# A change to a kernel

A Trainium2 kernel in raw Bass. Each change is traced through the code before it is run; then its result is given, and at the end why.

## The inputs

From the reference program:

~~~python
kernel_name = 'mk_adj_resnorm_d1_adj_r2_6542ea'
_drawn_inputs = setup_inputs
def setup_inputs(seed: int=0):
    np.random.seed(seed)
    _w = jnp.asarray
    def _rec_inputs():
        import jax
        import jax.numpy as jnp
        _gk = jax.random.key(seed)
        x = -8.776e-05 + 1 * jax.random.normal(jax.random.fold_in(_gk, 1), (10000, 128), jnp.float32)
        _a = jax.random.bernoulli(jax.random.fold_in(_gk, 2), 0.0002, (10000, 10000))
        _a = jnp.logical_or(_a, jnp.eye(10000, dtype=bool))
        _af = _a.astype(jnp.float32)
        _af = _af * jax.random.uniform(jax.random.fold_in(_gk, 3), (10000, 10000), jnp.float32, 0.05, 1)
        adj = _af
        return (x, adj)
    x, adj = _rec_inputs()
    def _L0_gnn_setup():
        import jax, jax.numpy as jnp
        import numpy as np
        N_USER = 10000
        N_ITEM = 10000
        HID = 128
        key = jax.random.key(seed)
        k1, k2, k3, k4, k5, k6, k7 = jax.random.split(key, 7)
        scale = 1.0 / np.sqrt(HID)
        return {'user_feat': jax.random.normal(k1, (N_USER, HID), dtype=jnp.float32), 'item_feat': jax.random.normal(k2, (N_ITEM, HID), dtype=jnp.float32), 'adj': jax.random.uniform(k3, (N_USER, N_ITEM), dtype=jnp.float32), 'W_item': jax.random.uniform(k4, (HID, HID), dtype=jnp.float32, minval=-scale, maxval=scale), 'b_item': jax.random.uniform(k5, (HID,), dtype=jnp.float32, minval=-scale, maxval=scale), 'W_user': jax.random.uniform(k6, (HID, HID), dtype=jnp.float32, minval=-scale, maxval=scale), 'b_user': jax.random.uniform(k7, (HID,), dtype=jnp.float32, minval=-scale, maxval=scale)}
    _L0_gnn_all = _L0_gnn_setup()
    _L0_gnn_in = {k: v for k, v in _L0_gnn_all.items() if k in ('item_feat', 'W_item', 'b_item', 'W_user', 'b_user')}
    del _L0_gnn_all
    return {'x': x, 'adj': adj, 'L0_gnn_item_feat': _L0_gnn_in['item_feat'], 'L0_gnn_W_item': _L0_gnn_in['W_item'], 'L0_gnn_b_item': _L0_gnn_in['b_item'], 'L0_gnn_W_user': _L0_gnn_in['W_user'], 'L0_gnn_b_user': _L0_gnn_in['b_user']}
def setup_inputs(seed=0):
    import zlib
    import numpy as np
    out = dict(_drawn_inputs(seed))
    spreads = {}
    factors = {}
    for name, (base, spread) in spreads.items():
        noise = np.random.default_rng([zlib.crc32(name.encode()), seed]).standard_normal(out[name].shape)
        drawn = base * np.exp(spread * noise) if base else spread * noise
        out[name] = jnp.asarray(drawn.astype(out[name].dtype))
    for name, factor in factors.items():
        out[name] = (out[name] * factor).astype(out[name].dtype)
    return out
~~~

## The kernel

This version passes the check below. Lines that stand in the diff are not repeated here, as marked.

~~~python
from contextlib import ExitStack
import numpy as np
import concourse.bass as bass
from concourse import mybir
from concourse.alu_op_type import AluOpType as ALU
F32 = mybir.dt.float32
F32R = mybir.dt.float32r
ACT = mybir.ActivationFunctionType
USERS, ITEMS, HID, P = 10000, 10000, 128, 128
EPS = 1e-5
GROUPS = 5
GROUP_USERS = USERS // GROUPS
BANK = 512
BANKS = -(-GROUP_USERS // BANK)
WIDTH = [min(BANK, GROUP_USERS - n * BANK) for n in range(BANKS)]
FULL_TILES = ITEMS // P
TAIL = ITEMS - FULL_TILES * P
TAIL_ROWS = 3 * TAIL
# ... lines 19 to 27 stand in the diff
FIRST_GROUP = 0
FIRST_BATCH = 0
assert STEPS % SLOTS == 0 and TAIL_STEP // SLOTS == BLOCKS - 1
BATCH = BANK // HID
H_BATCHES = -(-H_TILES // BATCH)
CHUNK = 4 * BATCH
CHUNKS = -(-H_TILES // CHUNK)
# ... lines 35 to 45 stand in the diff
        def sb(name, shape, dtype=F32):
            return ctx.enter_context(nc.sbuf_tensor(name, shape, dtype))
        def sem(name):
            return ctx.enter_context(nc.semaphore(name))
        raw = sb("raw", [P, SLOTS, GROUP_USERS])
        hi = sb("hi", [P, SLOTS, GROUP_USERS], F32R)
        lo = sb("lo", [P, SLOTS, GROUP_USERS], F32R)
        h_hi = sb("h_hi", [P, H_TILES + 1, HID], F32R)
        h_lo = sb("h_lo", [P, H_TILES + 1, HID], F32R)
        h_tail = sb("h_tail", [TAIL_ROWS, HID], F32R)
        h_sum = sb("h_sum", [P, BATCH * HID])
        res = sb("res", [P, GROUP_USERS])
        stage = sb("stage", [P, 2, CHUNK * P])
        relu = stage[:, 0, 0:GROUP_USERS]
        norm = stage[:, 1, 0:SUBS * HID].rearrange("p (s c) -> p s c", c=HID)
        w_item = sb("w_item", [P, HID])
        w_user = sb("w_user", [P, HID])
# ... lines 63 to 81 stand in the diff
        h_lo_ready = sem("h_lo_ready")
        w_hi_ready = sem("w_hi_ready")
        w_lo_ready = sem("w_lo_ready")
# ... lines 85 to 90 stand in the diff
        y_ready = sem("y_ready")
# ... lines 92 to 140 stand in the diff
            with sp.Fori(4 * (CHUNKS - 2), BLOCKS - 1) as b:
# ... lines 142 to 155 stand in the diff
            pool.dma_start(b_user_col[:, :], b_user).then_inc(biases_loaded, 16)
            pool.memset(ident[:, :], 0.0).then_inc(ident_ready, 1)
            pool.wait_ge(ident_ready, 1)
            pool.affine_select(out=ident[:, :], in_=ident[:, :], compare_op=ALU.not_equal, fill=1.0,
                               base=0, pattern=[[-1, P]], channel_multiplier=1).then_inc(ident_ready, 1)
# ... lines 161 to 187 stand in the diff
                               h_sum[:, 0:tiles * HID], ACT.Copy).then_inc(h_hi_ready, 1)
            def relus(e):
                for n, cols in banks():
# ... lines 191 to 263 stand in the diff
                dve.wait_ge(h_psum_done, q + 1)
                dve.tensor_tensor(h_sum[:, 0:tiles * HID].rearrange("p (t c) -> p t c", c=HID),
                                  aux[:, bank, 0:tiles * HID].rearrange("p (t c) -> p t c", c=HID),
                                  b_item_all[:, :].unsqueeze(1).to_broadcast([P, tiles, HID]),
                                  ALU.add).then_inc(h_sum_ready, 1)
            def subtract_h(q, tiles=BATCH):
                dve.wait_ge(h_hi_ready, q + 1)
                part = (slice(None), bass.ds(q * BATCH, tiles), slice(None))
# ... lines 272 to 306 stand in the diff
                              ALU.subtract).then_inc(w_lo_ready, 1)
            def subtract_block_and_h(b, bank, tiles=BATCH):
                for j in range(SLOTS):
                    if j == 0:
                        add_bias(b + 1, bank, tiles)
                    if j == SLOTS // 2:
                        subtract_h(b + 1, tiles)
                    subtract_step(0, b, j)
            add_bias(FIRST_BATCH, 0)
            subtract_h(FIRST_BATCH)
            with dve.Fori(0, BLOCKS - 2, 2) as b:
                subtract_block_and_h(b, 1)
                subtract_block_and_h(b + 1, 0)
            subtract_block_and_h(BLOCKS - 2, 1, tiles=H_TILES - (H_BATCHES - 1) * BATCH)
            subtract_last_block(0)
            with dve.Fori(1, GROUPS) as g:
# ... lines 323 to 360 stand in the diff
                for t in range(q * BATCH, min((q + 1) * BATCH, H_TILES)):
                    at = (t - chunk * CHUNK) * P
                    done = pe.matmul(aux[:, q % 2, (t % BATCH) * HID:(t % BATCH + 1) * HID],
                                     stage[:, chunk % 2, at:at + P], w_item[:, :], start=True, stop=True)
                done.then_inc(h_psum_done, 1)
# ... lines 366 to 400 stand in the diff
                    for s in range(n * SUBS_PER_BANK, (n + 1) * SUBS_PER_BANK):
                        users, col = SUB_USERS[s], (s % SUBS_PER_BANK) * P
                        done = pe.transpose(aux[0:users, n, col:col + HID], res[:, s * P:s * P + users], ident[:, :])
                    done.then_inc(transposed, 1)
            pe.wait_ge(weights_loaded, 32)
# ... lines 406 to 427 stand in the diff
    from concourse.bass_utils import run_bass_kernel_spmd
    def by_group(a_T):
        rows = a_T.shape[0]
        return np.ascontiguousarray(a_T.reshape(rows, GROUPS, GROUP_USERS).transpose(1, 0, 2)).reshape(
            GROUPS * rows, GROUP_USERS)
    adj_T = np.asarray(adj).T
    tail = adj_T[FULL_TILES * P:]
    item_T = np.zeros((HID, H_TILES * P), np.asarray(L0_gnn_item_feat).dtype)
    item_T[:, :ITEMS] = np.asarray(L0_gnn_item_feat).T
    arrays = {
        "adj_T": by_group(np.concatenate([adj_T, tail, tail])),
        "x_T": by_group(np.ascontiguousarray(np.asarray(x).T)),
        "item_T": item_T,
        "w_item_T": np.ascontiguousarray(np.asarray(L0_gnn_W_item).T),
        "w_user_T": np.ascontiguousarray(np.asarray(L0_gnn_W_user).T),
        "b_item": np.asarray(L0_gnn_b_item),
        "b_user": np.asarray(L0_gnn_b_user).reshape(HID, 1),
    }
    nc = bacc.Bacc("TRN2", target_bir_lowering=False, num_devices=1)
    ins = [nc.dram_tensor(name, a.shape, mybir.dt.from_np(a.dtype), kind="ExternalInput").ap()
           for name, a in arrays.items()]
    out = nc.dram_tensor("out", (USERS, HID), F32, kind="ExternalOutput").ap()
    build(nc, *ins, out)
    result = run_bass_kernel_spmd(nc, [arrays], core_ids=[0])
    return result.results[0]["out"]
~~~

## The check

Each version is built for the chip and then run in the instruction-level simulator with its race detector on. The run must end, and the outputs must be finite and agree with the reference within bounds. A version can fail by a data race, a semaphore race, a deadlock, NaN or inf, wrong values, a read of memory that it has not written, or a refusal by the build. The simulator fills memory that was never written with NaN and refuses most reads of bytes that still belong to an earlier tile.

## Change 1, to the kernel above

~~~diff
--- before.py
+++ after.py
@@ -19,9 +19,10 @@
 LO_ROW = 2 * TAIL
 H_TILES = FULL_TILES + 1
 GROUP_ROWS = FULL_TILES * P + TAIL_ROWS
-TAIL_STEP, X_STEP = FULL_TILES, FULL_TILES + 1
+X_STEP, TAIL_STEP = FULL_TILES, FULL_TILES + 1
 STEPS = FULL_TILES + 2
-COUNTED = STEPS - 1
+SPLIT = STEPS - 1
+MULTIPLIED = STEPS - 2
 SLOTS = 4
 BLOCKS = STEPS // SLOTS
 GROUP_START = 0
@@ -35,11 +36,14 @@
 SUBS = -(-GROUP_USERS // P)
 SUB_USERS = [min(P, GROUP_USERS - s * P) for s in range(SUBS)]
 SUBS_PER_BANK = BANK // P
+HALF_BANKS = BANKS // 2
+HALF_SUBS = SUBS // 2
 STATS_BLOCKS = (2, 3)
-MERGE_BLOCK, VAR_BLOCK, RSTD_BLOCK, SHIFT_BLOCK = 4, 5, 6, 7
+MERGE_BLOCKS = (4, 5)
+RSTD_BLOCKS = (6, 7)
 NORM_BLOCKS = (8, 9)
+WOVEN = 10
 STORE_BLOCK = 11
-WOVEN = 10
 def build(nc, adj_T, x_T, item_T, w_item_T, w_user_T, b_item, b_user, out):
     ctx = ExitStack()
     with ctx:
@@ -63,19 +67,23 @@
         b_item_all = sb("b_item_all", [P, HID])
         b_user_col = sb("b_user_col", [HID, 1])
         ident = sb("ident", [P, P])
+        eps_col = sb("eps_col", [P, 1])
         stats = sb("stats", [P, SUBS, 6])
         moments = sb("moments", [P, SUBS, 2])
         std = sb("std", [P, SUBS])
+        guess = sb("guess", [P, SUBS])
+        check = sb("check", [P, SUBS])
         rstd = sb("rstd", [P, SUBS])
         shift = sb("shift", [P, SUBS])
         acc = ctx.enter_context(nc.psum_tensor("acc", [P, BANKS, BANK], F32))
         aux = ctx.enter_context(nc.psum_tensor("aux", [P, BANKS, BANK], F32))
         weights_loaded = sem("weights_loaded")
         biases_loaded = sem("biases_loaded")
+        item_first_loaded = sem("item_first_loaded")
         item_loaded = [sem(f"item_loaded{i}") for i in range(2)]
         raw_loaded = [sem(f"raw_loaded{j}") for j in range(SLOTS)]
         ident_ready = sem("ident_ready")
-        moments_ready = sem("moments_ready")
+        fills_ready = sem("fills_ready")
         h_psum_done = sem("h_psum_done")
         h_sum_ready = sem("h_sum_ready")
         h_hi_ready = sem("h_hi_ready")
@@ -85,6 +93,8 @@
         tail_stacked = sem("tail_stacked")
         hi_ready = sem("hi_ready")
         lo_ready = sem("lo_ready")
+        tail_hi_ready = sem("tail_hi_ready")
+        tail_lo_ready = sem("tail_lo_ready")
         step_done = sem("step_done")
         acc_done = sem("acc_done")
         relu_done = sem("relu_done")
@@ -92,49 +102,62 @@
         transposed = sem("transposed")
         stats_taken = sem("stats_taken")
         merged = sem("merged")
-        var_ready = sem("var_ready")
         std_ready = sem("std_ready")
+        guess_ready = sem("guess_ready")
+        check_ready = sem("check_ready")
         rstd_ready = sem("rstd_ready")
         shift_ready = sem("shift_ready")
         normed = sem("normed")
+        normed_too = sem("normed_too")
         out_stored = sem("out_stored")
         block = ctx.enter_context(nc.Block())
         def banks():
             return [(n, slice(n * BANK, n * BANK + WIDTH[n])) for n in range(BANKS)]
         @block.sync
         def _(sp):
-            def load_items(c):
-                lo_tile, hi_tile = c * CHUNK, min((c + 1) * CHUNK, H_TILES)
-                sp.dma_start(stage[:, c % 2, 0:(hi_tile - lo_tile) * P],
-                             item_T[:, lo_tile * P:hi_tile * P]).then_inc(item_loaded[c % 2], 16)
-            def load_step(g, b, j, rows=P, first=False):
-                if not first:
-                    sp.wait_ge(lo_ready, g * STEPS + b * SLOTS + (j - SLOTS + 1))
+            def load_items(c, skip=0):
+                first, end = c * CHUNK + skip, min((c + 1) * CHUNK, H_TILES)
+                sp.dma_start(stage[:, c % 2, skip * P:(end - c * CHUNK) * P],
+                             item_T[:, first * P:end * P]).then_inc(item_loaded[c % 2], 16)
+            def load(g, b, j):
                 row = g * GROUP_ROWS + b * (SLOTS * P) + j * P
-                sp.dma_start(raw[0:rows, j, :], adj_T[bass.ds(row, rows), :]).then_inc(raw_loaded[j], 16)
-            def load_block(g, b, first=False):
+                sp.dma_start(raw[:, j, :], adj_T[bass.ds(row, P), :]).then_inc(raw_loaded[j], 16)
+            def load_start(g):
+                for j in range(SLOTS - 1):
+                    sp.wait_ge(lo_ready, g * SPLIT + (j - SLOTS + 2))
+                    load(g, GROUP_START, j)
+                sp.wait_ge(tail_lo_ready, g * BANKS)
+                load(g, GROUP_START, SLOTS - 1)
+            def load_block(g, b):
                 for j in range(SLOTS):
-                    load_step(g, b, j, first=first)
+                    sp.wait_ge(lo_ready, g * SPLIT + b * SLOTS + (j - SLOTS + 1))
+                    load(g, b, j)
             def load_last_block(g):
-                b = BLOCKS - 1
                 for j in range(SLOTS - 2):
-                    load_step(g, b, j)
-                load_step(g, b, SLOTS - 2, rows=TAIL_ROWS)
-                sp.wait_ge(lo_ready, g * STEPS + (X_STEP - SLOTS + 1))
-                sp.dma_start(raw[:, SLOTS - 1, :], x_T[bass.ds(g * P, P), :]).then_inc(raw_loaded[SLOTS - 1], 16)
-            def store(e):
-                sp.wait_ge(normed, e + 1)
-                whole = SUBS - 1
-                rows = out[bass.ds(e * GROUP_USERS, whole * P), :].rearrange("(s p) c -> p s c", p=P)
-                sp.dma_start(rows, norm[:, 0:whole, :]).then_inc(out_stored, 16)
-                sp.dma_start(out[bass.ds(e * GROUP_USERS + whole * P, SUB_USERS[whole]), :],
-                             norm[0:SUB_USERS[whole], whole, :]).then_inc(out_stored, 16)
-            load_items(0)
-            load_block(0, 0, first=True)
+                    sp.wait_ge(lo_ready, g * SPLIT + ((BLOCKS - 1) * SLOTS + j - SLOTS + 1))
+                    load(g, BLOCKS - 1, j)
+                sp.wait_ge(lo_ready, g * SPLIT + (X_STEP - SLOTS + 1))
+                sp.dma_start(raw[:, SLOTS - 2, :], x_T[bass.ds(g * P, P), :]).then_inc(raw_loaded[SLOTS - 2], 16)
+                sp.wait_ge(lo_ready, g * SPLIT + (TAIL_STEP - SLOTS + 1))
+                sp.dma_start(raw[0:TAIL_ROWS, SLOTS - 1, :],
+                             adj_T[bass.ds(g * GROUP_ROWS + FULL_TILES * P, TAIL_ROWS), :]
+                             ).then_inc(raw_loaded[SLOTS - 1], 16)
+            def store(e, first, end):
+                whole = min(end, SUBS - 1)
+                rows = out[bass.ds(e * GROUP_USERS + first * P, (whole - first) * P), :]
+                sp.dma_start(rows.rearrange("(s p) c -> p s c", p=P), norm[:, first:whole, :]
+                             ).then_inc(out_stored, 16)
+                if whole < end:
+                    sp.dma_start(out[bass.ds(e * GROUP_USERS + whole * P, SUB_USERS[whole]), :],
+                                 norm[0:SUB_USERS[whole], whole, :]).then_inc(out_stored, 16)
+            sp.dma_start(stage[:, 0, 0:BATCH * P], item_T[:, 0:BATCH * P]).then_inc(item_first_loaded, 16)
+            load(FIRST_GROUP, 0, 0)
+            load_items(0, skip=BATCH)
+            for j in range(1, SLOTS):
+                load(FIRST_GROUP, 0, j)
             load_items(1)
             for c in range(2, CHUNKS):
-                start = 1 if c == 2 else 4 * (c - 2)
-                with sp.Fori(start, 4 * (c - 1)) as b:
+                with sp.Fori(1 if c == 2 else 4 * (c - 2), 4 * (c - 1)) as b:
                     load_block(0, b)
                 sp.wait_ge(h_psum_done, 4 * (c - 1))
                 load_items(c)
@@ -142,14 +165,20 @@
                 load_block(0, b)
             load_last_block(0)
             with sp.Fori(1, GROUPS) as g:
-                with sp.Fori(0, STORE_BLOCK) as b:
+                load_start(g)
+                with sp.Fori(1, STORE_BLOCK) as b:
                     load_block(g, b)
-                store(g - 1)
+                sp.wait_ge(normed, g * 2)
+                store(g - 1, 0, SUBS)
                 with sp.Fori(STORE_BLOCK, BLOCKS - 1) as b:
                     load_block(g, b)
                 load_last_block(g)
-            store(GROUPS - 1)
-            sp.wait_ge(out_stored, 32 * GROUPS)
+            e = GROUPS - 1
+            for half in range(2):
+                sp.wait_ge(normed, e * 2 + half + 1)
+                sp.wait_ge(normed_too, half + 1)
+                store(e, half * HALF_SUBS, (half + 1) * HALF_SUBS)
+            sp.wait_ge(out_stored, 32 * e + 16 * 3)
         @block.gpsimd
         def _(pool):
             pool.dma_start(b_item_all[:, :], b_item.partition_broadcast(P)).then_inc(biases_loaded, 16)
@@ -161,27 +190,32 @@
             pool.wait_ge(h_lo_ready, H_BATCHES)
             for row, part in ((0, h_hi), (TAIL, h_lo), (2 * TAIL, h_hi)):
                 pool.dma_start(h_tail[row:row + TAIL, :], part[0:TAIL, FULL_TILES, :]).then_inc(tail_stacked, 16)
+            def add_residual(e):
+                for n, cols in banks():
+                    pool.wait_ge(relu_done, e * BANKS + n + 1)
+                    pool.tensor_tensor(res[:, cols], relu[:, cols], res[:, cols], ALU.add).then_inc(y_ready, 1)
+            with pool.Fori(0, GROUPS) as e:
+                add_residual(e)
         @block.scalar
         def _(act):
-            def round_step(g, b, j, rows=P, first=False):
+            def round_tile(g, b, j):
                 act.wait_ge(raw_loaded[j], g * (16 * BLOCKS) + b * 16 + 16)
-                if b is not GROUP_START:
-                    act.wait_ge(step_done, g * COUNTED + b * SLOTS + (j - SLOTS + 1))
-                elif not first and j < SLOTS - 1:
-                    act.wait_ge(step_done, g * COUNTED + (j - SLOTS + 2))
-                act.activation(hi[0:rows, j, :], raw[0:rows, j, :], ACT.Copy).then_inc(hi_ready, 1)
-            def round_block(g, b, first=False):
-                for j in range(SLOTS):
-                    round_step(g, b, j, first=first)
+                act.activation(hi[:, j, :], raw[:, j, :], ACT.Copy).then_inc(hi_ready, 1)
+            def round_step(g, b, j):
+                act.wait_ge(step_done, g * MULTIPLIED + b * SLOTS + (j - SLOTS + 1))
+                round_tile(g, b, j)
             def round_last_block(g):
-                b = BLOCKS - 1
                 for j in range(SLOTS - 2):
-                    round_step(g, b, j)
-                round_step(g, b, SLOTS - 2, rows=TAIL_ROWS)
+                    round_step(g, BLOCKS - 1, j)
+                act.wait_ge(step_done, g * MULTIPLIED + (X_STEP - SLOTS + 1))
+                act.wait_ge(raw_loaded[SLOTS - 2], g * (16 * BLOCKS) + 16 * BLOCKS)
+                act.activation(hi[:, SLOTS - 2, :], raw[:, SLOTS - 2, :], ACT.Copy).then_inc(hi_ready, 1)
+                act.activation(res[:, :], raw[:, SLOTS - 2, :], ACT.Copy)
+                act.wait_ge(step_done, g * MULTIPLIED + (TAIL_STEP - SLOTS + 1))
                 act.wait_ge(raw_loaded[SLOTS - 1], g * (16 * BLOCKS) + 16 * BLOCKS)
-                act.wait_ge(step_done, g * COUNTED + (X_STEP - SLOTS + 1))
-                act.activation(res[:, :], raw[:, SLOTS - 1, :], ACT.Copy)
-                round_step(g, b, SLOTS - 1)
+                for n, cols in banks():
+                    act.activation(hi[0:TAIL_ROWS, SLOTS - 1, cols], raw[0:TAIL_ROWS, SLOTS - 1, cols],
+                                   ACT.Copy).then_inc(tail_hi_ready, 1)
             def round_h(q, tiles=BATCH):
                 act.wait_ge(h_sum_ready, q + 1)
                 act.activation(h_hi[:, bass.ds(q * BATCH, tiles), :].rearrange("p t c -> p (t c)"),
@@ -191,73 +225,78 @@
                     act.wait_ge(acc_done, e * BANKS + n + 1)
                     act.activation(relu[:, cols], acc[:, n, 0:WIDTH[n]], ACT.Relu,
                                    bias=b_user_col[:, 0:1]).then_inc(relu_done, 1)
-            def take_root(e):
-                act.wait_ge(var_ready, e + 1)
-                act.activation(std[:, :], rstd[:, :], ACT.Sqrt).then_inc(std_ready, 1)
-            def normalise(e, subs):
-                if subs[0] == 0:
-                    act.wait_ge(shift_ready, e + 1)
-                    act.wait_ge(out_stored, 32 * e)
-                for s in subs:
-                    n, users = s // SUBS_PER_BANK, SUB_USERS[s]
-                    col = (s % SUBS_PER_BANK) * P
+            def take_root(e, half):
+                act.wait_ge(merged, e * 2 + half + 1)
+                subs = slice(half * HALF_SUBS, (half + 1) * HALF_SUBS)
+                act.activation(std[:, subs], moments[:, subs, 1], ACT.Sqrt, bias=eps_col[:, 0:1]
+                               ).then_inc(std_ready, 1)
+            def normalise(e, half, step=1):
+                if half == 0:
+                    act.wait_ge(out_stored, e * 32)
+                act.wait_ge(shift_ready, e * 2 + half + 1)
+                for s in range(half * HALF_SUBS, (half + 1) * HALF_SUBS, step):
+                    n, users, col = s // SUBS_PER_BANK, SUB_USERS[s], (s % SUBS_PER_BANK) * P
                     done = act.activation(norm[0:users, s, :], aux[0:users, n, col:col + HID], ACT.Identity,
                                           bias=shift[0:users, s:s + 1], scale=rstd[0:users, s:s + 1])
-                if s == SUBS - 1:
-                    done.then_inc(normed, 1)
+                done.then_inc(normed, 1)
             act.dma_start(w_item[:, :], w_item_T).then_inc(weights_loaded, 16)
             act.dma_start(w_user[:, :], w_user_T).then_inc(weights_loaded, 16)
             act.preload_act_table(ACT.Sqrt)
             act.wait_ge(weights_loaded, 32)
             act.wait_ge(biases_loaded, 32)
             act.activation(h_hi[:, H_TILES, :], w_user[:, :], ACT.Copy).then_inc(w_hi_ready, 1)
-            def round_block_and_h(b, first=False, tiles=BATCH):
+            def round_block_and_h(b, round_one=round_step, tiles=BATCH):
                 for j in range(SLOTS):
                     if j == SLOTS // 2:
                         round_h(b + 1, tiles)
-                    round_step(0, b, j, first=first)
+                    round_one(0, b, j)
             round_h(0)
-            round_block_and_h(0, first=True)
+            round_block_and_h(0, round_one=round_tile)
             with act.Fori(1, BLOCKS - 2) as b:
                 round_block_and_h(b)
             round_block_and_h(BLOCKS - 2, tiles=H_TILES - (H_BATCHES - 1) * BATCH)
             round_last_block(0)
+            act.wait_ge(fills_ready, 2)
             with act.Fori(1, GROUPS) as g:
                 e = g - 1
-                for b in range(WOVEN):
+                for j in range(SLOTS - 2):
+                    act.wait_ge(step_done, g * MULTIPLIED + (j - SLOTS + 3))
+                    round_tile(g, GROUP_START, j)
+                relus(e)
+                for j in range(SLOTS - 2, SLOTS):
+                    round_tile(g, GROUP_START, j)
+                for b in range(1, WOVEN):
                     for j in range(SLOTS):
-                        if b == 0 and j == SLOTS - 1:
-                            relus(e)
-                        if b == VAR_BLOCK and j == SLOTS // 2:
-                            take_root(e)
+                        if b in MERGE_BLOCKS and j == SLOTS // 2:
+                            take_root(e, MERGE_BLOCKS.index(b))
                         if b in NORM_BLOCKS and j == 0:
-                            half = NORM_BLOCKS.index(b)
-                            normalise(e, range(half * SUBS // 2, (half + 1) * SUBS // 2))
+                            normalise(e, NORM_BLOCKS.index(b))
                         round_step(g, b, j)
                 with act.Fori(WOVEN, BLOCKS - 1) as b:
-                    round_block(g, b)
+                    for j in range(SLOTS):
+                        round_step(g, b, j)
                 round_last_block(g)
-            relus(GROUPS - 1)
-            take_root(GROUPS - 1)
-            normalise(GROUPS - 1, range(SUBS))
+            e = GROUPS - 1
+            relus(e)
+            take_root(e, 0)
+            take_root(e, 1)
+            normalise(e, 0, step=2)
+            normalise(e, 1, step=2)
         @block.vector
         def _(dve):
             def subtract_step(g, b, j):
-                dve.wait_ge(hi_ready, g * STEPS + b * SLOTS + (j + 1))
+                dve.wait_ge(hi_ready, g * SPLIT + b * SLOTS + (j + 1))
                 dve.tensor_tensor(lo[:, j, :], raw[:, j, :], hi[:, j, :].bitcast(F32),
                                   ALU.subtract).then_inc(lo_ready, 1)
-            def subtract_block(g, b):
-                for j in range(SLOTS):
-                    subtract_step(g, b, j)
             def subtract_last_block(g):
-                b = BLOCKS - 1
-                for j in range(SLOTS - 2):
-                    subtract_step(g, b, j)
-                dve.wait_ge(hi_ready, g * STEPS + (TAIL_STEP + 1))
+                for j in range(SLOTS - 1):
+                    subtract_step(g, BLOCKS - 1, j)
                 third = slice(LO_ROW, LO_ROW + TAIL)
-                dve.tensor_tensor(hi[third, SLOTS - 2, :], raw[third, SLOTS - 2, :],
-                                  hi[third, SLOTS - 2, :].bitcast(F32), ALU.subtract).then_inc(lo_ready, 1)
-                subtract_step(g, b, SLOTS - 1)
+                for n, cols in banks():
+                    dve.wait_ge(tail_hi_ready, g * BANKS + n + 1)
+                    dve.tensor_tensor(hi[third, SLOTS - 1, cols], raw[third, SLOTS - 1, cols],
+                                      hi[third, SLOTS - 1, cols].bitcast(F32), ALU.subtract
+                                      ).then_inc(tail_lo_ready, 1)
             def add_bias(q, bank, tiles=BATCH):
                 if q is not FIRST_BATCH:
                     dve.wait_ge(h_lo_ready, q)
@@ -272,35 +311,50 @@
                 dve.tensor_tensor(h_lo[part].rearrange("p t c -> p (t c)"), h_sum[:, 0:tiles * HID],
                                   h_hi[part].rearrange("p t c -> p (t c)").bitcast(F32),
                                   ALU.subtract).then_inc(h_lo_ready, 1)
-            def add_residual(e):
-                for n, cols in banks():
-                    dve.wait_ge(relu_done, e * BANKS + n + 1)
-                    dve.tensor_tensor(res[:, cols], relu[:, cols], res[:, cols], ALU.add).then_inc(y_ready, 1)
-            def take_stats(e, bank_list):
-                for n in bank_list:
+            def take_stats(e, half):
+                for n in range(half * HALF_BANKS, (half + 1) * HALF_BANKS):
                     dve.wait_ge(transposed, e * BANKS + n + 1)
                     for s in range(n * SUBS_PER_BANK, (n + 1) * SUBS_PER_BANK):
                         users, col = SUB_USERS[s], (s % SUBS_PER_BANK) * P
                         done = dve.bn_stats(stats[0:users, s, :], aux[0:users, n, col:col + HID])
                     done.then_inc(stats_taken, 1)
-            def await_stats(e):
-                dve.wait_ge(stats_taken, (e + 1) * BANKS)
-            def merge_stats(e):
-                for s in range(SUBS):
+            def await_stats(e, half):
+                dve.wait_ge(stats_taken, e * BANKS + (half + 1) * HALF_BANKS)
+            def merge_stats(half):
+                for s in range(half * HALF_SUBS, (half + 1) * HALF_SUBS):
                     done = dve.bn_aggr(moments[0:SUB_USERS[s], s, :], stats[0:SUB_USERS[s], s, :])
                 done.then_inc(merged, 1)
-            def guard_variance(e):
-                dve.wait_ge(merged, e + 1)
-                dve.tensor_scalar(rstd[:, :], moments[:, :, 1], EPS, None, ALU.add).then_inc(var_ready, 1)
-            def invert_std(e):
-                dve.wait_ge(std_ready, e + 1)
-                dve.reciprocal(rstd[:, :], std[:, :]).then_inc(rstd_ready, 1)
-            def make_shift(e):
-                dve.wait_ge(rstd_ready, e + 1)
-                dve.scalar_tensor_tensor(out=shift[:, :], in0=moments[:, :, 0], scalar=-1.0, in1=rstd[:, :],
+            def make_scale(e, half, between=lambda i: None):
+                subs, nth = slice(half * HALF_SUBS, (half + 1) * HALF_SUBS), e * 2 + half + 1
+                dve.wait_ge(std_ready, nth)
+                dve.reciprocal(guess[:, subs], std[:, subs]).then_inc(guess_ready, 1)
+                between(0)
+                dve.wait_ge(guess_ready, nth)
+                dve.scalar_tensor_tensor(out=check[:, subs], in0=moments[:, subs, 1], scalar=EPS, in1=guess[:, subs],
+                                         op0=ALU.add, op1=ALU.mult).then_inc(check_ready, 1)
+                dve.wait_ge(check_ready, nth * 3 - 2)
+                dve.tensor_tensor(check[:, subs], check[:, subs], guess[:, subs], ALU.mult).then_inc(check_ready, 1)
+                between(1)
+                dve.wait_ge(check_ready, nth * 3 - 1)
+                dve.tensor_scalar(check[:, subs], check[:, subs], -0.5, 1.5, ALU.mult, ALU.add
+                                  ).then_inc(check_ready, 1)
+                dve.wait_ge(check_ready, nth * 3)
+                dve.tensor_tensor(rstd[:, subs], check[:, subs], guess[:, subs], ALU.mult).then_inc(rstd_ready, 1)
+                between(2)
+                dve.wait_ge(rstd_ready, nth)
+                dve.scalar_tensor_tensor(out=shift[:, subs], in0=moments[:, subs, 0], scalar=-1.0, in1=rstd[:, subs],
                                          op0=ALU.mult, op1=ALU.mult).then_inc(shift_ready, 1)
-            dve.memset(moments[:, :, :], 1.0).then_inc(moments_ready, 1)
-            dve.wait_ge(moments_ready, 1)
+                between(3)
+            def normalise_too(e, half):
+                dve.wait_ge(shift_ready, e * 2 + half + 1)
+                for s in range(half * HALF_SUBS + 1, (half + 1) * HALF_SUBS, 2):
+                    n, users, col = s // SUBS_PER_BANK, SUB_USERS[s], (s % SUBS_PER_BANK) * P
+                    done = dve.tensor_scalar(norm[0:users, s, :], aux[0:users, n, col:col + HID],
+                                             rstd[0:users, s:s + 1], shift[0:users, s:s + 1], ALU.mult, ALU.add)
+                done.then_inc(normed_too, 1)
+            dve.memset(moments[:, :, :], 1.0).then_inc(fills_ready, 1)
+            dve.memset(eps_col[:, :], EPS).then_inc(fills_ready, 1)
+            dve.wait_ge(fills_ready, 2)
             dve.wait_ge(w_hi_ready, 1)
             dve.wait_ge(biases_loaded, 32)
             dve.tensor_tensor(h_lo[:, H_TILES, :], w_user[:, :], h_hi[:, H_TILES, :].bitcast(F32),
@@ -323,38 +377,37 @@
                 e = g - 1
                 for b in range(WOVEN):
                     if b in STATS_BLOCKS:
-                        half = STATS_BLOCKS.index(b)
-                        take_stats(e, range(half * BANKS // 2, (half + 1) * BANKS // 2))
-                    if b == MERGE_BLOCK:
-                        await_stats(e)
-                    if b == VAR_BLOCK:
-                        guard_variance(e)
-                    if b == RSTD_BLOCK:
-                        invert_std(e)
-                    if b == SHIFT_BLOCK:
-                        make_shift(e)
+                        take_stats(e, STATS_BLOCKS.index(b))
+                    if b in MERGE_BLOCKS:
+                        await_stats(e, MERGE_BLOCKS.index(b))
+                        subtract_step(g, b, 0)
+                        merge_stats(MERGE_BLOCKS.index(b))
+                        for j in range(1, SLOTS):
+                            subtract_step(g, b, j)
+                    elif b in RSTD_BLOCKS:
+                        make_scale(e, RSTD_BLOCKS.index(b), between=lambda j: subtract_step(g, b, j))
+                    else:
+                        for j in range(SLOTS):
+                            subtract_step(g, b, j)
+                with dve.Fori(WOVEN, BLOCKS - 1) as b:
                     for j in range(SLOTS):
-                        if b == 0 and j == SLOTS - 1:
-                            add_residual(e)
                         subtract_step(g, b, j)
-                        if b == MERGE_BLOCK and j == 0:
-                            merge_stats(e)
-                with dve.Fori(WOVEN, BLOCKS - 1) as b:
-                    subtract_block(g, b)
                 subtract_last_block(g)
             e = GROUPS - 1
-            add_residual(e)
-            take_stats(e, range(BANKS))
-            await_stats(e)
-            merge_stats(e)
-            guard_variance(e)
-            invert_std(e)
-            make_shift(e)
+            for half in range(2):
+                take_stats(e, half)
+                await_stats(e, half)
+                merge_stats(half)
+                make_scale(e, half)
+            normalise_too(e, 0)
+            normalise_too(e, 1)
         @block.tensor
         def _(pe):
             def multiply_h(q):
                 chunk = q * BATCH // CHUNK
-                if q * BATCH % CHUNK == 0:
+                if q == 0:
+                    pe.wait_ge(item_first_loaded, 16)
+                elif q == 1 or q * BATCH % CHUNK == 0:
                     pe.wait_ge(item_loaded[chunk % 2], 16 * (chunk // 2 + 1))
                 if q >= 2:
                     pe.wait_ge(h_sum_ready, q - 1)
@@ -366,35 +419,33 @@
             def multiply(n, j, weights, moving, start=False, stop=False, rows=P):
                 return pe.matmul(acc[:, n, 0:WIDTH[n]], weights, moving[0:rows, j, n * BANK:n * BANK + WIDTH[n]],
                                  start=start, stop=stop)
+            def multiply_first_step(g):
+                pe.wait_ge(lo_ready, g * SPLIT + 1)
+                for n in range(BANKS):
+                    if g is not FIRST_GROUP:
+                        pe.wait_ge(relu_done, g * BANKS + (n - BANKS + 1))
+                    multiply(n, 0, h_hi[:, 0, :], hi, start=True)
+                    multiply(n, 0, h_lo[:, 0, :], hi)
+                    done = multiply(n, 0, h_hi[:, 0, :], lo)
+                done.then_inc(step_done, 1)
             def multiply_step(g, k):
-                j = k % SLOTS
-                count = g * STEPS + (k + 1)
-                w_hi, w_lo = h_hi[:, k, :], h_lo[:, k, :]
-                if 0 < k < FULL_TILES:
-                    pe.wait_ge(hi_ready, count)
-                    for n in range(BANKS):
-                        multiply(n, j, w_hi, hi)
-                    for n in range(BANKS):
-                        multiply(n, j, w_lo, hi)
-                    pe.wait_ge(lo_ready, count)
-                    for n in range(BANKS):
-                        done = multiply(n, j, w_hi, lo)
-                elif k == TAIL_STEP:
-                    pe.wait_ge(lo_ready, count)
-                    for n in range(BANKS):
-                        done = multiply(n, j, h_tail[:, :], hi, rows=TAIL_ROWS)
-                else:
-                    pe.wait_ge(lo_ready, count)
-                    for n in range(BANKS):
-                        if k == 0 and g is not FIRST_GROUP:
-                            pe.wait_ge(relu_done, g * BANKS + (n - BANKS + 1))
-                        multiply(n, j, w_hi, hi, start=(k == 0))
-                        multiply(n, j, w_lo, hi)
-                        done = multiply(n, j, w_hi, lo, stop=(k == X_STEP))
-                        if k == X_STEP:
-                            done.then_inc(acc_done, 1)
-                if k != X_STEP:
-                    done.then_inc(step_done, 1)
+                pe.wait_ge(hi_ready, g * SPLIT + (k + 1))
+                for n in range(BANKS):
+                    multiply(n, k % SLOTS, h_hi[:, k, :], hi)
+                for n in range(BANKS):
+                    multiply(n, k % SLOTS, h_lo[:, k, :], hi)
+                pe.wait_ge(lo_ready, g * SPLIT + (k + 1))
+                for n in range(BANKS):
+                    done = multiply(n, k % SLOTS, h_hi[:, k, :], lo)
+                done.then_inc(step_done, 1)
+            def multiply_last_steps(g):
+                pe.wait_ge(lo_ready, (g + 1) * SPLIT)
+                for n in range(BANKS):
+                    multiply(n, SLOTS - 2, h_hi[:, H_TILES, :], hi)
+                    multiply(n, SLOTS - 2, h_lo[:, H_TILES, :], hi)
+                    multiply(n, SLOTS - 2, h_hi[:, H_TILES, :], lo)
+                    pe.wait_ge(tail_lo_ready, g * BANKS + n + 1)
+                    multiply(n, SLOTS - 1, h_tail[:, :], hi, rows=TAIL_ROWS, stop=True).then_inc(acc_done, 1)
             def transpose_banks(e):
                 for n in range(BANKS):
                     pe.wait_ge(y_ready, e * BANKS + n + 1)
@@ -406,22 +457,25 @@
             pe.wait_ge(ident_ready, 2)
             multiply_h(0)
             multiply_h(1)
-            for k in range(STEPS):
+            for k in range(FULL_TILES):
                 if k % SLOTS == 0:
                     if k // SLOTS + 2 < H_BATCHES:
                         multiply_h(k // SLOTS + 2)
-                    pe.wait_ge(h_lo_ready, min(k // SLOTS + 1, H_BATCHES))
-                if k == TAIL_STEP:
-                    pe.wait_ge(tail_stacked, 48)
-                if k == X_STEP:
-                    pe.wait_ge(w_lo_ready, 1)
-                multiply_step(FIRST_GROUP, k)
+                    pe.wait_ge(h_lo_ready, k // SLOTS + 1)
+                if k == 0:
+                    multiply_first_step(FIRST_GROUP)
+                else:
+                    multiply_step(FIRST_GROUP, k)
+            pe.wait_ge(w_lo_ready, 1)
+            pe.wait_ge(tail_stacked, 48)
+            multiply_last_steps(FIRST_GROUP)
             with pe.Fori(1, GROUPS) as g:
-                for k in range(STEPS):
+                multiply_first_step(g)
+                for k in range(1, FULL_TILES):
                     if k == SLOTS:
-                        if_first = g - 1
-                        transpose_banks(if_first)
+                        transpose_banks(g - 1)
                     multiply_step(g, k)
+                multiply_last_steps(g)
             transpose_banks(GROUPS - 1)
 def kernel(x, adj, L0_gnn_item_feat, L0_gnn_W_item, L0_gnn_b_item, L0_gnn_W_user, L0_gnn_b_user):
     import concourse.bacc as bacc
~~~

### Trace

1. Diff in order.
- Constants: `X_STEP`=78 and `TAIL_STEP`=79 swap; `SPLIT`=79, `MULTIPLIED`=78; half-bank and half-sub constants; block schedule.
- Buffers: `eps_col`, `guess`, `check`. Semaphores: `item_first_loaded`, `fills_ready`, `tail_hi_ready`, `tail_lo_ready`, `guess_ready`, `check_ready`, `normed_too`.
- sync: `load`, `load_start`, x into `raw` slot 2, tail into slot 3, stores of `norm` by range.
- gpsimd: takes `add_residual` (`relu`, `res`, `y_ready`).
- scalar: `hi`, x and `res` copies, per-bank tail, halved root and normalise.
- vector: per-bank tail subtraction, halved statistics, refined reciprocal, `normalise_too` on `aux` and `norm`.
- tensor: first, middle and last steps split; `acc` banks, `step_done`, `acc_done`.

2. Constants: 10000 = 78*128 + 16, so `TAIL`=16, `TAIL_ROWS`=48, `H_TILES`=79, `STEPS`=80, `BLOCKS`=20, `BANKS`=4, `SUBS`=16. Each group raises `lo_ready` and `hi_ready` 79 times (k=0..78), `step_done` 78 times (k=0..77), and `tail_lo_ready` 4 times. Each raw slot gets 20 loads, or 320, matching `g * (16 * BLOCKS)`.

3. Space per partition. raw, hi and lo take 96000; h_hi and h_lo 81920; h_tail 512; h_sum 2048; res 8000; stage 16384; the weights 1024; b_item_all 512; b_user_col 4; ident 512; stats 384; moments 128; std, rstd and shift 192. That is 207620. The additions are 4 + 64 + 64, giving 207752 against about 208 KiB. The space closes.

4. Middle steps. `round_step` waits for `g * MULTIPLIED + b * SLOTS + (j - SLOTS + 1)`. For b=1, j=0 that is 78g+1, which is step 0 finished in slot 0. For b=10, j=2 it is 78g+39, step 38 in the same slot. The x copy waits for 78g+75 (step 74) and the tail for 78g+76 (step 75). All are right.

5. Group turnover on `hi`. For g=1, j=0 the wait is 78-2+1 = 77, step 76 of group 0; j=1 waits for 78, step 77. Slots 2 and 3 are rounded after `relus(e)`, whose `acc_done` waits cover all last matmuls. `lo` slots follow through `hi_ready`. Does the scalar queue deadlock before `relus`? The last matmuls need only the x and tail tiles of group 0, already rounded. That closes.

6. Group turnover on `raw`. `load_start(1)` waits for `lo_ready` 77, 78, 79 at j=0, 1, 2, then `tail_lo_ready` 4 at j=3. Slots 0, 1 and 2 last held steps 76, 77 and 78, so the vector reads are covered. But who else reads slot 2? The scalar engine issues
`act.activation(hi[:, SLOTS - 2, :], raw[:, SLOTS - 2, :], ACT.Copy).then_inc(hi_ready, 1)`
and then
`act.activation(res[:, :], raw[:, SLOTS - 2, :], ACT.Copy)`.
The second has no increment. The first raises `hi_ready` to 79; the vector engine subtracts and raises `lo_ready` to 79; sync then issues `load(g, GROUP_START, 2)` over the whole of `raw[:, 2, :]`.

7. Does another edge hold that load behind the `res` copy? The tail rounding follows the copy on the scalar queue, and `tail_lo_ready` derives from it, but sync waits for `tail_lo_ready` only after issuing the slot 2 load. The j=0 and j=1 waits rest on steps 76 and 77. No edge exists. The old code issued the `res` copy before the x rounding, so `hi_ready` stood behind it; the new order removes that. The subtraction may usually outlast the copy, but that is timing, not an order. This read against DMA write recurs for g=1..4.

8. `res` users. Pool reads after `relu_done`, which comes from later activations on the strict-FIFO scalar engine. Pool output goes through `y_ready` to the transposes. The next `res` write waits for 78g+75, after the transposes at k=4. Pool touches only SBUF there, so the operands are legal.

9. Scale chain. `eps_col` and `moments` are filled before use, `fills_ready` 2 is awaited by scalar, and the partial last sub has 1.0 in its unused rows. For nth=1 the `check_ready` waits are 1, 2, 3; for nth=2 they are 4, 5, 6. `std_ready` and `rstd_ready` each rise once per half. The refinement `1.5 - 0.5*(var+eps)*guess^2` times `guess` is a Newton step for the inverse root. Values close.

10. Final normalise. Scalar waits for `out_stored` at 128 before writing `norm`. `normalise_too(4, 0)` on vector waits only for `shift_ready` 9, which vector raises itself. Its chain goes through `std_ready` and `take_root`, both issued before scalar's `out_stored` wait. `store(3, 0, SUBS)` reads `norm` by DMA, issued in group 4 at block 11. Later loads follow on the same queue, but the Trainium skill's DMA page says completion is not FIFO per issuing engine and that the completion semaphore is the ordering. So the odd-sub writes into `norm` are formally unordered with that store's reads.

11. The same tail on PSUM: scalar reads `aux` subs 0, 2, 4, 6 (banks 0 and 1) while vector reads 1, 3, 5, 7 of the same banks. Does anything separate the engines? Both start after `shift_ready`; scalar's half 0 waits for 9 and vector arrives there after 10, with no wait on `normed`. The Trainium skill's PSUM page says two engines on one bank and quadrant collide even on disjoint columns, reads included. For half 1 both may start at once on banks 2 and 3. This is another unordered pair.

12. Remaining counts. Stores in groups 0..3 give 32 each, then 16 + 32 at the end, matching `32 * e + 16 * 3`. `normed` at g is 2g. `item_first_loaded` covers q=0 and q=1 waits for the rest of chunk 0. PE's last step waits for `lo_ready` 79(g+1) and the tail per bank. No hang appears.

13. Weighing: the counts and arithmetic hold, and the run should end. Three access pairs lack order: the `res` copy against the slot 2 load, the vector writes to `norm` against the previous store, and shared `aux` banks at the end. The first is met at the turn from group 0 to group 1 and has no ordering edge on any schedule. A data race is forecast, the slot 2 load being the earliest.

Verdict before the run: it fails with a data race (chance of passing: 10 in 100).

### Result

The version failed with a data race.

~~~text
RaceCondition: Single-core race (core 0)
WRITE(raw) without proper synchronization with prior op READ(raw) which is Activation instruction #103, but this WRITE is only synchronized with Activation instructions through #102. The current op is SDMA packets on HWDGE queue of SP (qSPDynamicHW) engines 0,1,2,3,4,5,6,7,8,9,10,11,12,13,14,15 (#88 on engine 0).
Prior Instruction I-603 : ACT Activation out=[dt.float32@res_set:[[2000, 128], [1, 2000]]] in=[dt.float32@raw_set+4000:[[8000, 128], [1, 2000]], 0, 1, 0] func=ActivationFunctionType.Copy 
Current Instruction I-295 :  SP DMACopy out=[dt.float32@raw_set+4000:[[8000, 128], [1, 2000]], R64[SP_bcreg0_lo:SP_bcreg0_hi]] in=[dt.float32@adj_T_set:R[SP_tmp_293][[2000, 128], [1, 2000]], R64[SP_bcreg0_lo:SP_bcreg0_hi]] queue=qSPDynamicHW mode=Copy oob_is_err=True cce_op=AluOpType.bypass single_packet=False ant_dge_precooked=True  update:S[raw_loaded2]+=16
~~~

## Trying a fix

Steps 6 and 7 found this fault: I-603 is the `res` copy, ACT #103, and I-295 the slot 2 load, ordered only through #102, the `hi` copy. The patch also mends step 10's unordered `norm` writes and step 11's shared `aux` banks.

~~~diff
--- before.py
+++ after.py
@@ -175,8 +175,8 @@
                 load_last_block(g)
             e = GROUPS - 1
-            for half in range(2):
-                sp.wait_ge(normed, e * 2 + half + 1)
-                sp.wait_ge(normed_too, half + 1)
-                store(e, half * HALF_SUBS, (half + 1) * HALF_SUBS)
+            sp.wait_ge(normed, e * 2 + 1)
+            store(e, 0, HALF_SUBS)
+            sp.wait_ge(normed_too, 1)
+            store(e, HALF_SUBS, SUBS)
             sp.wait_ge(out_stored, 32 * e + 16 * 3)
         @block.gpsimd
@@ -210,6 +210,6 @@
                 act.wait_ge(step_done, g * MULTIPLIED + (X_STEP - SLOTS + 1))
                 act.wait_ge(raw_loaded[SLOTS - 2], g * (16 * BLOCKS) + 16 * BLOCKS)
+                act.activation(res[:, :], raw[:, SLOTS - 2, :], ACT.Copy)
                 act.activation(hi[:, SLOTS - 2, :], raw[:, SLOTS - 2, :], ACT.Copy).then_inc(hi_ready, 1)
-                act.activation(res[:, :], raw[:, SLOTS - 2, :], ACT.Copy)
                 act.wait_ge(step_done, g * MULTIPLIED + (TAIL_STEP - SLOTS + 1))
                 act.wait_ge(raw_loaded[SLOTS - 1], g * (16 * BLOCKS) + 16 * BLOCKS)
@@ -281,6 +281,5 @@
             take_root(e, 0)
             take_root(e, 1)
-            normalise(e, 0, step=2)
-            normalise(e, 1, step=2)
+            normalise(e, 0)
         @block.vector
         def _(dve):
@@ -347,6 +346,7 @@
                 between(3)
             def normalise_too(e, half):
+                dve.wait_ge(out_stored, e * 32)
                 dve.wait_ge(shift_ready, e * 2 + half + 1)
-                for s in range(half * HALF_SUBS + 1, (half + 1) * HALF_SUBS, 2):
+                for s in range(half * HALF_SUBS, (half + 1) * HALF_SUBS):
                     n, users, col = s // SUBS_PER_BANK, SUB_USERS[s], (s % SUBS_PER_BANK) * P
                     done = dve.tensor_scalar(norm[0:users, s, :], aux[0:users, n, col:col + HID],
@@ -400,5 +400,4 @@
                 merge_stats(half)
                 make_scale(e, half)
-            normalise_too(e, 0)
             normalise_too(e, 1)
         @block.tensor
~~~

With `res` copied first, `hi_ready` 79 stands behind both reads of slot 2, so the load does too. The vector engine waits for `out_stored` 128 before touching `norm`, and at the end scalar takes banks 0 and 1 and vector banks 2 and 3. `normed` ends at 9, `normed_too` at 1, `out_stored` at 176, which match the new waits. No space is added. A further fault in the left-out lines or in the build remains the main risk. Chance of passing: 86 in 100.

The patched version passed the check.

The run confirms that the race is gone; the patched version was not run on a chip. Reversing the two copies cures it and gives up rounding x before `res`. The `norm` order was already there, so "step 10's unordered `norm` writes" is false, and the vector wait on `out_stored` adds more order than needed. Splitting the `aux` banks gives up sharing each half; no run tested it alone, so it is not proven.

## Why change 1 failed

The rule, which the message applies, is that a DMA's write must be synchronized with every prior read of the same bytes by a compute engine. Before the change the `res` copy came ahead of the rounding that raised `hi_ready`, and ScalarE's strict FIFO, stated on the Trainium skill's PSUM page, put that count behind the copy. The change issues the copy after that rounding, so the count no longer covers it.

On a chip (not run) nothing forbids overwriting x early. Yet the skill pages' formulas give about 1852 ns for the copy, against about 2241 ns for the subtraction plus about 600 ns to first byte, so timing likely hides it and harm is unclear.

The trace in hindsight. Steps 6 and 7 decided it. Step 10 is false: "formally unordered with that store's reads". Within one ring a later packet's write comes after an earlier packet's read. The 128-partition loads after `store(g - 1, 0, SUBS)` use all 16 engines, and `raw_loaded` leads from them to `normalise_too`. Step 13's "Three access pairs lack order" is therefore false: two do. Step 11's pair holds, but the first run never reached it; the patched version gives ScalarE banks 0 and 1 and VectorE banks 2 and 3.

To carry over. When a change places a second reader of a buffer after the instruction whose increment releases that buffer, check that the refill's wait also covers the second reader.
